# A change to a kernel

A Trainium2 kernel in raw Bass. Each change is traced through the code before it is run; then its result is given, and at the end why.

## The inputs

From the reference program:

~~~python
kernel_name = 'mk_seq_postln_d1_jaxref_r8_17b564'
~~~

The reference program's inputs, by name, type and shape:

~~~text
L0_attn_x: float32 [16, 512, 128]
L0_attn_Wz: float32 [128, 256]
L0_attn_Win: float32 [128, 648]
L0_attn_Wzg: float32 [256, 512]
L0_attn_Wout: float32 [512, 128]
L0_attn_dt_bias: float32 [8]
L0_attn_A_log: float32 [8]
L0_attn_D_param: float32 [8]
L0_ffn_P_w: float32 [64, 128]
L0_ffn_U1: float32 [12, 64]
L0_ffn_U2: float32 [12, 64]
L0_ffn_U3: float32 [12, 64]
L0_ffn_W1: float32 [12, 512, 128]
L0_ffn_W2: float32 [12, 128, 512]
L0_ffn_b2: float32 [12, 128]
~~~

## The kernel

This version passes the check below. Parts that the changes do not touch are left out, as marked.

~~~python
from contextlib import ExitStack
import numpy as np
import concourse.bass as bass
from concourse import mybir
F32 = mybir.dt.float32
F32R = mybir.dt.float32r
I32 = mybir.dt.int32
U32 = mybir.dt.uint32
ALU = mybir.AluOpType
ACT = mybir.ActivationFunctionType
AX = mybir.AxisListType
P = 128
D = 128
NB, T = 16, 512
NC = T // P
H, HD, NS = 8, 64, 64
NQ = H // 2
# ... lines 18 to 20 left out
E, TOPK = 12, 3
HID = 512
NH = HID // P
NG = E * D // T
EG = E // NG
# ... lines 26 to 28 left out
LN_EPS = 1e-5
# ... lines 30 to 39 left out
MIX_USE = {u[0]: n for n, u in enumerate(MIX_USES)}
# ... lines 41 to 44 left out
START_BANK = {(0, f"zg{q}"): q for q in range(4)}
# ... lines 46 to 48 left out
START_FREE = {(0, f"zg{q}"): ("Xd", 0, q + 1) for q in range(4)}
START_FREE.update({(0, "X2"): ("silu", 0, 1), (0, "X3"): ("silu", 0, 2), (0, "lg"): ("silu", 1, 2), (1, "X2"): ("Xd", 1, 1), (1, "X3"): ("silu", 1, 1), (1, "BC"): ("zg", 0, 1),
                   (1, "dtB"): ("zg", 0, 2), (1, "z0"): ("zg", 0, 3), (1, "z1"): ("zg", 0, 4),
                   (1, "X0"): ("BC", 1, 1), (1, "X1"): ("dt_raw", 1, 1)})
NX = 2
class Batch:
    def __init__(self, reg, off):
        self.reg, self.off = reg, off
    def prev(self):
        return Batch(self.reg, self.off - 1)
    def index(self):
        if self.reg is None:
            return self.off
        return self.reg + self.off if self.off else self.reg
# ... lines 63 to 66 left out
def layer_program(nc, x, Wz, Win, Wzg, Wout, dt_bias, A_log, D_param, P_w, U1T, U2T, U3T, W1T, W2T, b2, out):
    ctx = ExitStack()
    with ctx:
        def sb(name, shape, dt=F32):
            return ctx.enter_context(nc.sbuf_tensor(name, shape, dt))
        sb("before_lines", [P, 32])
        w1_hi, w1_lo = sb("w1_hi", [P, E, HID], F32R), sb("w1_lo", [P, E, HID], F32R)
        w2_hi, w2_lo = sb("w2_hi", [P, NH, E * D], F32R), sb("w2_lo", [P, NH, E * D], F32R)
# ... lines 75 to 78 left out
        wout = sb("wout", [P, NQ, D])
        b2_tab = sb("b2_tab", [P, NC, D], F32R)
        ident = sb("ident", [P, P])
        ident_c = ident[:, :].unsqueeze(1).to_broadcast([P, NC, P])
        strict_r = sb("strict_r", [P, P], F32R)
        x_in = sb("x_in", [P, NC, D])
        xT = sb("xT", [P, T])
        halves_at = nc.sbuf_base
        xT_hi, xT_lo = sb("xT_hi", [P, T], F32R), sb("xT_lo", [P, T], F32R)
        S_wide = nc.alloc_sbuf_tensor_at("S_wide", [P, 2, 2, NQ * HD], F32, offset=halves_at)
        BT, CT = sb("BT", [P, T]), sb("CT", [P, T])
# ... lines 90 to 93 left out
        Wt = sb("Wt", [P, 2, 2 * T])
        S, St = sb("S", [P, NC - 1, NQ * HD]), sb("St", [P, NQ * HD])
        S_last = S[:, 1:NC - 1, :]
        S_pad = [S_wide[:, 0], S_wide[:, 1], S_last]
        pw, ut = S[0:P_w.shape[0], 0, 0:D], S[0:P_w.shape[0], 0, D:2 * D]
        ctd = sb("ctd", [P, 2, T - P])
        dA_t, cum_t = sb("dA_t", [P, P]), sb("cum_t", [P, P])
        seg_b = [sb(f"seg_b{n}", [P, T]) for n in range(2)]
        zg = sb("zg", [P, NQ, T])
        dt_s = sb("dt_s", [P, 6, NC * H])
        silu = Wt[:, 0, :].rearrange("p (k t) -> p k t", k=NK)
        strict = zg[:, 0, 0:P]
        Xde = Wt[:, :, :].rearrange("p a b -> p (a b)")[:, 0:(NC - 1) * DI].rearrange("p (c n) -> p c n", c=NC - 1)
        rows, bias_rows = sb("rows", [P, P]), sb("bias_rows", [P, 2, P], F32R)
        row_b = [sb(f"row_b{n}", [P, T]) for n in range(2)]
        dw_dram = nc.dram_tensor("dw_rows", (E, T), F32, kind="Internal").ap()
        dA_dram = nc.dram_tensor("dA_rows", (H, T), F32, kind="Internal").ap()
        cum_dram = nc.dram_tensor("cum_rows", (H, T), F32, kind="Internal").ap()
        fbuf = sb("fbuf", [P, 4, T])
        x1 = fbuf[:, 0, :].rearrange("p (c d) -> p c d", c=NC)
        x1T = fbuf[:, 1, :]
        acc = sb("acc", [P, NC, D])
        acc_odd = sb("acc_odd", [P, D])
        wide = [fbuf[:, 2, :], fbuf[:, 3, :]]
        sp_hi, sp_lo = sb("sp_hi", [P, NH, T], F32R), sb("sp_lo", [P, NH, T], F32R)
# ... lines 119 to 123 left out
        dw2_new, dw2 = sb("dw2_new", [P, NC, E]), sb("dw2", [P, NC, E])
        dwpad = sb("dwpad", [P, 2, P], F32R)
        dw1_cols = dwpad[:, 0, 0:E * NC].bitcast(F32)
        dw3_cols = dwpad[:, :, B2ROW:B2ROW + 3 * NX2 * E].rearrange("p x (q c e) -> p q x c e", q=3, c=NX2)
        dw3 = fbuf[:, 3, T // 2:T // 2 + NC * E].rearrange("p (c e) -> p c e", c=NC)
        dw3_x = dw3.rearrange("p (x c) e -> p x c e", c=NX2)
        st6, mv, nrm = sb("st6", [P, NC, 6]), sb("mv", [P, NC, 2]), sb("nrm", [P, 6, NC])
        delta, a_rows = sb("delta", [P, NC, H]), sb("a_rows", [P, H, NC])
        a = a_rows[:, :, :].rearrange("p h c -> p c h")
        a_parts, a_sums = sb("a_parts", [P, 2, NC, H], F32R), sb("a_sums", [P, 2, NC, H])
        a_hi, a_lo = a_parts[:, 0], a_parts[:, 1]
# ... lines 135 to 140 stand in the diff
        bias_b, neg_a, d_b = sb("bias_b", [P, H]), sb("neg_a", [P, H]), sb("d_b", [P, H])
        xb = [ctx.enter_context(nc.psum_tensor(f"mix_bank{n}", [P, T], F32)) for n in range(NX)]
        hb = [ctx.enter_context(nc.psum_tensor(f"exp_bank{n}", [P, T], F32)) for n in range(NH)]
        rb = ctx.enter_context(nc.psum_tensor("turn_bank", [P, T], F32))
        unit = ctx.enter_context(nc.psum_tensor("unit_bank", [P, T], F32))
        prods = {}
        def product(name, n, step=1, start=0, less=0):
            prods[name] = Product(ctx.enter_context(nc.semaphore(name)), name, n, step, start, less)
        for name, n in dict(
            ps_xT=1, xT=1, xT_lo=1, ps_dtB=1, dt_raw=1, dt_v=15, dt_s=2, dt_q=1, a_split=1, ps_BC=1, BC=1,
            ps_z=NK, tanh=NK, silu=NK, silu_hi=NK, silu_lo=NK, ps_X=NC, Xd=NC, ps_zg=NQ, zg=NQ,
            ps_dA=1, dA=1, ecum=1, ps_G=1, Gm=1, ps_ends=1, end_sum=1, ends=1, end_dt=1, Xde=NC - 1,
            ps_st=2, state=NC - 2, st_tmp=NC - 2, ctd=NQ, scan=H, G_dt=H, W=H,
            ps_yw=NQ, ps_ys=NQ, gated=NQ, ps_out=1, v=1,
            ln1_v=7, ln1_s=2, x1=1, ps_x1T=1, x1T=1, ps_lg=1, lg=1, rt_v=8, rt_s=1, dw=1, ps_dwT=1, dwT=1, dw3T=1, dw3=2,
            ps_h=E - 1, ps_h_full=NH, gelu=NH,
            gelu_hi=NH, gelu_lo=NH // 2, gelu_lo_v=NH // 2, ps_b2=1, acc=1,
            ps_y=NC * NG, comb=NC * (E + 1), ln2_v=7, ln2_s=2, o=1,
        ).items():
            product(name, n)
        product("G_skip", H, 1, 1)
        product("S_zero", 1, 1, 1)
        product("S_full", 1, 1, 1)
# ... lines 164 to 171 stand in the diff
        product("x_in", 1, 16)
        product("stored", 1, 16)
        product("dw_out", 1, 16)
        product("rates_out", 2, 16)
        for n in range(2):
            product(f"row_in{n}", E // 2, 16, less=2 - n)
            product(f"seg_in{n}", H // 2, 16, 1)
            product(f"ctd_in{n}", NQ, 16)
# ... lines 180 to 186 stand in the diff
            v = (b.off - p.start) * p.n * p.step + ((p.n if k is None else k) - p.less) * p.step
            seen = waited.setdefault(id(eng), {})
            if (b.reg is None and v <= 0) or seen.get(name, -10**9) >= v:
                return
            seen[name] = v
            eng.wait_ge(p.sem, v if b.reg is None else b.reg * (p.n * p.step) + v)
            if eng is SP:
                alone(SP)
        def alone(eng):
            eng.nop(nofuse=True)
        def sig(name, ins):
            p = prods[name]
            p.done += 1
            ins.then_inc(p.sem, p.step)
        def link(eng, name, b, ins, count):
            count[0] += 1
            sig(name, ins)
            wait(eng, name, b, count[0])
        def mm3(ps, pairs, start=True, stop=True, before=lambda j: None, onto=False):
            last = None
            n = len(pairs)
            for j, (s_hi, s_lo, m_hi, m_lo) in enumerate(pairs):
                before(j)
                nc.tensor.matmul(ps, s_hi, m_hi, start=start and j == 0, stop=False, skip_group_check=onto)
                nc.tensor.matmul(ps, s_hi, m_lo, start=False, stop=False, skip_group_check=onto)
                last = nc.tensor.matmul(ps, s_lo, m_hi, start=False, stop=stop and j == n - 1, skip_group_check=onto)
            return last
# ... lines 214 to 216 left out
        def mix_bank(b, use):
            if (b.off, use) in START_BANK:
                if (b.off, use) in START_FREE:
                    name, off, k = START_FREE[b.off, use]
                    wait(nc.tensor, name, Batch(None, off), k)
                return bank_of(use, b)
            n, before = mix_number(b.off, use), None
            for i in range(max(b.off - 1, 0), b.off + 1):
                for u in MIX_USES if i else MIX_FIRST:
                    if (i, u[0]) == (b.off, use):
                        break
                    if mix_number(i, u[0]) == n and (i, u[0]) not in START_BANK and not (i < 2 and u[0] == "dwT"):
                        before = u, Batch(None, i)
# ... lines 230 to 233 left out
        def last_batch(b):
            return b.reg is None and b.off == NB - 1
        def hidden(b):
            return (2, 3, 0, 1) if last_batch(b) else range(NH)
        def first(b):
            return b.reg is None and b.off == 0
        def bank_of(use, b):
            if (b.off, use) in START_BANK:
                return (hb + [rb] + xb)[START_BANK[b.off, use]]
            return xb[mix_number(b.off, use)]
        tok = lambda c: slice(c * P, (c + 1) * P)
        PE, DVE, AC, PO, SP = nc.tensor, nc.vector, nc.scalar, nc.gpsimd, nc.sync
# ... lines 246 to 249 left out
        def round_rest(n, src, hi, lo):
            DVE.tensor_copy(hi, src).then_inc(sems["chain"], 1)
            DVE.wait_ge(sems["chain"], n)
            DVE.tensor_tensor(lo, src, hi.bitcast(F32), ALU.subtract).then_inc(sems["cast"], 1)
        def setup(eng):
            if eng is SP:
# ... lines 256 to 259 left out
                SP.dma_start(neg_a[:, :], A_log.partition_broadcast(P)).then_inc(sems["decay_par"], 16)
                SP.dma_start(d_b[:, :], D_param.partition_broadcast(P)).then_inc(sems["decay_par"], 16)
                SP.dma_start(st_wzg, Wzg.rearrange("(k p) n -> p k n", p=P)).then_inc(sems["wzg"], 16)
                SP.wait_ge(sems["pad"], 5)
                SP.dma_start(dA_dram.rearrange("h (c t) -> (h c) t", t=P), cum_t[0:H * NC, :]).then_inc(sems["zero"], 16)
                SP.dma_start(pw, P_w[:, :]).then_inc(sems["small"], 16)
                for r, u in enumerate((U1T, U2T, U3T)):
                    SP.dma_start(ut[:, r * E:(r + 1) * E], u[:, :]).then_inc(sems["small"], 16)
                load_w(SP, range(RING))
                SP.dma_start(acc[:, :, :], x_rows(Batch(None, 1))).then_inc(sems["x_first"], 16)
            if eng is PO:
                PO.memset(ident[:, :], 0.0).then_inc(sems["ident"], 1)
# ... lines 272 to 277 stand in the diff
                PO.memset(BT[:, :], 0.0).then_inc(sems["pad"], 1)
                PO.memset(cum_t[:, :], 0.0).then_inc(sems["pad"], 1)
                for m in (one[:, :], strict):
                    PO.memset(m, 1.0).then_inc(sems["masks"], 1)
                PO.memset(dwpad[:, :, :].bitcast(F32), 0.0).then_inc(sems["masks"], 1)
                PO.iota(iota_i[:, :], pattern=[[1, E]], base=0, channel_multiplier=0).then_inc(sems["masks"], 1)
                PO.wait_ge(sems["masks"], 4)
                PO.affine_select(out=strict, in_=strict, compare_op=ALU.is_gt, fill=0.0, base=0,
                                 pattern=[[-1, P]], channel_multiplier=1).then_inc(sems["masks"], 1)
            if eng is DVE:
                DVE.wait_ge(sems["win"], 16)
                DVE.wait_ge(sems["pad"], 1)
# ... lines 290 to 292 left out
            if eng is PE:
                PE.wait_ge(sems["ident"], 2)
            if eng is AC:
                AC.preload_act_table_set(LOG_EXP)
                AC.wait_ge(sems["pad"], 5)
        def setup_z(eng):
# ... lines 299 to 302 left out
            if eng is PE:
                PE.wait_ge(sems["cast"], 1)
                PE.wait_ge(sems["wbdt"], 2)
        def setup_masks(eng):
            if eng is DVE:
                DVE.wait_ge(sems["masks"], 5)
                DVE.wait_ge(sems["ident"], 2)
                DVE.tensor_copy(strict_r[:, :], strict)
                DVE.tensor_copy(one_r[:, :], one[:, :]).then_inc(sems["cast"], 1)
                DVE.tensor_copy(iota_e[:, :], iota_i[:, :]).then_inc(sems["cast"], 1)
                DVE.tensor_copy(unit[:, :].rearrange("p (c t) -> p c t", c=NC), ident_c).then_inc(sems["cast"], 1)
                DVE.wait_ge(sems["decay_par"], 48)
        def setup_zg(eng):
# ... lines 316 to 318 left out
            if eng is DVE:
                DVE.wait_ge(sems["wzg_hi"], 1)
                DVE.scalar_tensor_tensor(wzg_lo[:, :, :], st_wzg, 0.5, wzg_hi[:, :, :].bitcast(F32),
                                         ALU.mult, ALU.subtract).then_inc(sems["cast"], 1)
                DVE.wait_ge(sems["cast"], NCAST)
# ... lines 324 to 327 left out
        late_stage = [acc[:, :, :].rearrange("p c d -> p (c d)"), x_in[:, :, :].rearrange("p c d -> p (c d)"),
                      seg_b[0][:, :], seg_b[1][:, :], x1T]
        def w_tile(k):
            if k < E:
                return W1T[:, k, :], w1_hi[:, k, :], w1_lo[:, k, :]
            kc, g = divmod(k - E, NG)
            cols = slice(g * T, (g + 1) * T)
            return W2T[kc * P:(kc + 1) * P, cols], w2_hi[:, kc, cols], w2_lo[:, kc, cols]
# ... lines 336 to 360 left out
        def split_w(eng, ks):
            for k in ks:
                _, hi, lo = w_tile(k)
                at, landed, n = w_stage(k)
                if k < NHP:
                    if eng is DVE:
                        DVE.wait_ge(landed, n)
                        DVE.tensor_copy(hi, at).then_inc(sems["w_hi_v"], 1)
                        DVE.wait_ge(sems["w_hi_v"], k + 1)
                elif eng is AC:
                    AC.wait_ge(landed, n)
                    AC.copy(hi, at).then_inc(sems["w_hi"], 1)
                if eng is (DVE if on_dve(k) else PO):
                    if k >= NHP:
                        eng.wait_ge(sems["w_hi"], k - NHP + 1)
                    eng.tensor_tensor(lo, at, hi.bitcast(F32), ALU.subtract).then_inc(sems["w_lo1" if on_dve(k) else "w_lo0"], 1)
        def load_b2(eng):
            if eng is PO:
                wait(PO, "state", Batch(None, 0))
                PO.memset(St[:, :], 0.0).then_inc(sems["b2_zero"], 1)
            if eng is SP:
                SP.wait_ge(sems["b2_zero"], 1)
                for part in range(3):
                    for c in range(NX2):
                        at = B2ROW + (part * NX2 + c) * E
                        SP.dma_start(St[at:at + E, c * D:(c + 1) * D], b2[:, :]).then_inc(sems["b2_in"], 16)
        def split_b2():
            lo = slice(B2LO, P)
# ... lines 389 to 394 left out
            DVE.tensor_tensor(St[lo, :], St[lo, :], both(lo)[:, 0].bitcast(F32), ALU.subtract).then_inc(sems["b2_cut"], 1)
# ... lines 396 to 399 left out
        def first_weights_ready(eng, k=N1 - 1):
# ... lines 401 to 408 left out
        def neg_a_ready(eng):
            if eng is AC:
                AC.wait_ge(sems["decay_par"], 48)
                AC.activation(neg_a[:, :], neg_a[:, :], ACT.Exp).then_inc(sems["alog"], 1)
            if eng is DVE:
                DVE.wait_ge(sems["alog"], 1)
                DVE.tensor_scalar(neg_a[:, :], neg_a[:, :], -1.0, None, ALU.mult).then_inc(sems["neg_a"], 1)
            if eng in (PO, DVE):
                eng.wait_ge(sems["neg_a"], 1)
        def router_product(eng):
            if eng is PE:
                PE.wait_ge(sems["small"], 16 * 4)
                PE.wait_ge(sems["pad"], 5)
                wait(PE, "Xd", Batch(None, 0), 1)
                PE.matmul(hb[0][:, 0:NR * E], pw, ut[:, 0:NR * E], start=True, stop=True).then_inc(sems["ps_r"], 1)
            if eng is DVE:
                DVE.wait_ge(sems["ps_r"], 1)
                DVE.tensor_copy(router[:, :], hb[0][:, 0:NR * E]).then_inc(sems["router"], 1)
        def mix_x(eng, b, early=False, parts=(0, 1)):
# ... lines 428 to 466 left out
        def mix_step(eng, b, on=PO, table=True, parts=(0, 1)):
# ... lines 468 to 535 left out
        def mix_z(eng, b, ks=range(NK)):
# ... lines 537 to 550 left out
        def mix_silu_split(eng, b, on=PO, ks=range(NK)):
            for k in ks:
                if eng is AC:
                    wait(AC, "silu", b, k + 1)
                    wait(AC, "ps_y", b.prev().prev())
# ... lines 556 to 560 left out
        def mix_X(eng, b, cs, on=DVE):
# ... lines 562 to 569 left out
        def mix_zg(eng, b, ns=range(NQ)):
            for q in ns:
# ... lines 572 to 576 left out
                if eng is AC:
                    wait(AC, "ps_zg", b, q + 1)
                    wait(AC, "ps_out", b.prev())
                    sig("zg", AC.copy(zg[:, q, :], bank_of(f"zg{q}", b)[:, :]))
        R1 = slice(0, H * NC)
        def mix_rates(eng, b, start=True):
# ... lines 583 to 746 left out
        def mix_decay(eng, b, h):
# ... lines 748 to 765 left out
            if eng is PO:
                wait(PO, "scan", b, h + 1)
                wait(PO, "G_dt" if first(b) else "G_skip", b, h + 1)
                sig("W", PO.tensor_tensor(W, W, Gh[h % 2][:, :, :].rearrange("p c t -> p (c t)"), ALU.mult))
        def mix_from_start(eng, b, q):
            if eng is DVE:
                wait(DVE, f"ctd_in{q % 2}", b, 2 * (q // 2 + 1))
                wait(DVE, "BC", b)
                sig("ctd", DVE.tensor_tensor(ctd[:, q % 2, :], ctd[:, q % 2, :], CT[:, P:T], ALU.mult))
        def skip_tables(eng):
            if eng is PO:
                PO.wait_ge(sems["decay_par"], 48)
                for n in range(2):
                    PO.tensor_tensor(row_b[n][:, :].rearrange("p (h t) -> p h t", h=NC),
                                     ident_c,
                                     d_b[:, n * NC:(n + 1) * NC].unsqueeze(2).to_broadcast([P, NC, P]),
                                     ALU.mult).then_inc(sems["diag"], 1)
        def mix_y_skip(eng, b, q):
            if eng is PE:
# ... lines 785 to 787 left out
                for c in range(NC):
                    for j in range(2):
                        h = 2 * q + j
                        PE.matmul(ps[j * HD:(j + 1) * HD, tok(c)], Xd[:, c, h * HD:(h + 1) * HD],
                                  row_b[h // NC][:, tok(h % NC)], start=(c == 0), stop=False)
        def mix_y_within(b, q, opens):
            ps = mix_bank(b, f"y{q}") if opens else bank_of(f"y{q}", b)
            wait(PE, "W", b, 2 * q + 2)
            for c in range(NC):
                for j in range(2):
                    h = 2 * q + j
                    at = j * T + c * P
                    last = PE.matmul(ps[j * HD:(j + 1) * HD, tok(c)], Xd[:, c, h * HD:(h + 1) * HD],
                                     Wt[:, q % 2, at:at + P], start=False, stop=not opens and c == NC - 1)
            sig("ps_yw", last)
        def mix_y_carried(b, q, opens):
# ... lines 804 to 810 left out
            for c in range(1, NC):
                for j in range(2):
                    n = slice(j * NS, (j + 1) * NS) if first(b) else slice(0, P)
                    state = (S[n, c - 1] if first(b) else S_pad[c - 1][:, j])[:, q * HD:(q + 1) * HD]
                    last = PE.matmul(ps[j * HD:(j + 1) * HD, tok(c)], state,
# ... lines 816 to 825 left out
        def mix_y(eng, b, q):
            if eng is SP and q + 2 < NQ:
                start_row(b, q + 2)
            if eng is DVE:
                wait(DVE, "ps_yw", b, q + 1)
                wait(DVE, "ps_ys", b, q + 1)
                wait(DVE, "zg", b, q + 1)
                sig("gated", DVE.tensor_tensor(zg[:, q, :], bank_of(f"y{q}", b)[:, :], zg[:, q, :], ALU.mult))
        def mix_out(eng, b):
            if eng is PE:
                ps = mix_bank(b, "out")
                for q in range(NQ):
                    wait(PE, "gated", b, q + 1)
                    for c in range(NC):
                        last = PE.matmul(ps[:, tok(c)], zg[:, q, tok(c)], wout[:, q, :], start=(q == 0 and c == 0),
                                         stop=(q == NQ - 1 and c == NC - 1))
                sig("ps_out", last)
            if eng is DVE:
                wait(DVE, "ps_out", b)
                wait(DVE, "x_in", b)
                sig("v", DVE.tensor_tensor(x_in[:, :, :], bank_of("out", b)[:, :].rearrange("p (c d) -> p c d", c=NC),
                                           x_in[:, :, :], ALU.add))
        def norm_stats(eng, b, pre, src, cs=range(NC)):
            veps, lnv, r0 = (nrm[:, k, cs[0]:cs[-1] + 1] for k in range(3))
            if eng is DVE:
                n = [0]
                for c in cs:
                    last = DVE.bn_stats(st6[:, c, :], src[:, c, :])
                link(DVE, pre + "_v", b, last, n)
                alone(DVE)
                for c in cs:
                    last = DVE.bn_aggr(mv[:, c, :], st6[:, c, :])
                link(DVE, pre + "_v", b, last, n)
                sig(pre + "_v", DVE.tensor_scalar(veps, mv[:, cs[0]:cs[-1] + 1, 1], LN_EPS, None, ALU.add))
# ... lines 860 to 867 stand in the diff
            veps, lnv, r0, t0, t1, rstd = (nrm[:, k, cs[0]:cs[-1] + 1] for k in range(6))
            if eng is DVE:
# ... lines 870 to 877 stand in the diff
                for c in cs:
                    last = DVE.tensor_scalar(dst[:, c, :], src[:, c, :], mv[:, c, 0:1], rstd[:, c - cs[0]:c - cs[0] + 1],
                                             ALU.subtract, ALU.mult)
                sig(done, last)
                wait(DVE, done, b)
        def route_norm(eng, b):
            route_stats(eng, b)
            route_scale(eng, b)
        def route_stats(eng, b, table=True):
            if eng is DVE:
                wait(DVE, "v", b)
            norm_stats(eng, b, "ln1", x_in)
            if eng is AC and table:
                AC.preload_act_table_set(LOG_EXP)
            norm_root(eng, b, "ln1")
        def route_scale(eng, b):
            norm_apply(eng, b, "ln1", x_in, x1, "x1", lambda: wait(DVE, "acc", b.prev()))
        def route_transpose(eng, b):
            if eng is PE:
                wait(PE, "x1", b)
                wait(PE, "acc", b.prev())
                for c in range(NC):
                    last = PE.transpose(rb[:, tok(c)], x1[:, c, :], ident[:, :])
                sig("ps_x1T", last)
            if eng is AC:
                wait(AC, "ps_x1T", b)
                wait(AC, "ps_lg", b.prev())
                sig("x1T", AC.copy(x1T, rb[:, :]))
        def route_logits(eng, b, on=AC):
            if eng is PE:
                wait(PE, "x1T", b)
                ps = mix_bank(b, "lg")
                for c in range(NC):
                    last = PE.matmul(ps[:, c * P:c * P + NR * E], x1T[:, tok(c)], router[:, :], start=True, stop=True)
                sig("ps_lg", last)
            if eng is on:
# ... lines 914 to 917 left out
                sig("lg", (AC.copy if on is AC else DVE.tensor_copy)(lg[:, :, :].rearrange("p (c r) e -> p c (r e)", c=NC),
                                  bank_of("lg", b)[:, :].rearrange("p (c n) -> p c n", c=NC)[:, :, 0:NR * E]))
        def route_weights(eng, b):
            NGR = NC * NR
            wide3 = [P, NGR, E]
            if eng is DVE:
# ... lines 924 to 929 left out
                link(DVE, "rt_v", b, last, n)
# ... lines 931 to 933 left out
                link(DVE, "rt_v", b, last, n)
                link(DVE, "rt_v", b, DVE.tensor_tensor(lg[:, :, :], lg[:, :, :], mx[:, :, 0:1].to_broadcast(wide3),
                                                       ALU.subtract), n)
# ... lines 937 to 939 left out
                link(DVE, "rt_v", b, last, n)
                link(DVE, "rt_v", b, DVE.tensor_tensor(hot[:, 0], hot[:, 0], hot[:, 1], ALU.add), n)
                link(DVE, "rt_v", b, DVE.tensor_tensor(hot[:, 0], hot[:, 0], hot[:, 2], ALU.add), n)
                wait(DVE, "rt_s", b)
                link(DVE, "rt_v", b, DVE.tensor_tensor(lg[:, :, :], lg[:, :, :], hot[:, 0], ALU.mult), n)
                link(DVE, "rt_v", b, DVE.tensor_reduce(ssum[:, :], lg[:, :, :], AX.X, ALU.add), n)
# ... lines 946 to 950 left out
                for r, dst in ((2, dw3), (0, dw1_cols.rearrange("p (e c) -> p c e", c=NC)), (1, dw2_new[:, :, :])):
                    last = DVE.tensor_tensor(dst, lv[:, :, r, :], rv[:, :, r:r + 1].to_broadcast([P, NC, E]), ALU.mult)
# ... lines 953 to 960 left out
                sig("dwr", DVE.tensor_tensor(dw3_cols[:, 1].bitcast(F32), dw3_x, dw3_cols[:, 0].bitcast(F32), ALU.subtract))
# ... lines 962 to 965 left out
        def spread_weight(eng, b, e):
            if eng is PE:
                PE.wait_ge(sems["dw0"], 1)
                if e < 2:
                    wait(PE, "zg", Batch(None, 1), e + 2)
                else:
                    wait(PE, "scan", b)
                for c in range(NC):
                    last = PE.transpose(spread_bank[e][:, tok(c)], dw1_cols[:, e * NC + c:e * NC + c + 1].to_broadcast([P, P]), ident[:, :])
                last.then_inc(sems["spread"], 1)
            if eng is AC:
                AC.wait_ge(sems["spread"], e + 1)
                AC.copy(wide[0], spread_bank[e][:, :]).then_inc(sems["weight0"], 1)
        def weigh_hidden(b, hcs):
            DVE.wait_ge(sems["weight0"], 1)
            wait(DVE, "ps_h", b, 1)
            for hc in hcs:
                DVE.tensor_tensor(hb[hc][:, :], hb[hc][:, :], wide[0], ALU.mult).then_inc(sems["scaled"], 1)
        def weigh_input(b, e):
            DVE.wait_ge(sems["spread"], e + 1)
            wait(DVE, "dwr", b)
            if e == 2:
                DVE.wait_ge(sems["scaled"], NH)
            ins = DVE.tensor_tensor(wide[e % 2], spread_bank[e][:, :], x1T, ALU.mult)
# ... lines 990 to 993 left out
        def first_split(eng, b, e):
            at, src = (e + 2) % NH, wide[1] if e else rb[:, :]
            if eng is AC:
# ... lines 997 to 999 left out
                sig("xw_hi", AC.copy(sp_hi[:, at, :], src))
            if eng is DVE:
                wait(DVE, "xw_hi", b, e + 2)
                sig("xw_lo", DVE.tensor_tensor(sp_lo[:, at, :], src, sp_hi[:, at, :].bitcast(F32), ALU.subtract))
        def route_rows(eng, b):
            if eng is PE:
# ... lines 1006 to 1010 left out
                ps = mix_bank(b, "dwT") if first(b) else mix_bank(Batch(b.reg, b.off + 1), "dwT")
                alone(PE)
                for n in range(2):
                    last = PE.transpose(ps[:, tok(n)], dwpad[:, n, :].bitcast(F32), ident[:, :])
                sig("ps_dwT", last)
            if eng is AC:
                wait(AC, "ps_dwT", b)
                wait(AC, "dw_out", b.prev())
                sig("dwT", AC.copy(rows[0:E * NC, :], bank_of("dwT", b)[0:E * NC, 0:P]))
                wait(AC, "ps_b2", b.prev())
                sig("dw3T", AC.copy(bias_rows[:, :, :], bank_of("dwT", b)[:, 0:2 * P].rearrange("p (x t) -> p x t", x=2)))
# ... lines 1022 to 1033 left out
        def expert_row(eng, b, e):
            if eng is DVE and first(b) and e == 2:
                weigh_input(b, e)
            elif eng is DVE:
# ... lines 1038 to 1042 left out
                sig("xw", DVE.tensor_tensor(wide[e % 2], rb[:, :], row_b[e % 2][:, :], ALU.mult))
# ... lines 1044 to 1046 left out
        def in_halves(b, e):
            if last_batch(b) and e == 0:
                return xT_hi[:, :], xT_lo[:, :]
            return sp_hi[:, (e + 2) % NH, :], sp_lo[:, (e + 2) % NH, :]
        def expert_split(eng, b, e, parts=(0, 1)):
            hi, lo = in_halves(b, e)
            early = slice(0, (NC - 1) * P)
            pieces = ((1, early), (2, tok(NC - 1))) if e == 0 else ((e + 2, slice(0, T)),)
            for k, (n, cols) in enumerate(pieces):
                if k not in parts:
                    continue
                if eng is AC:
                    wait(AC, "xw", b, e + 1)
                    if last_batch(b) and e == 0:
                        wait(AC, "ps_X", b)
                    else:
                        wait(AC, "ps_y", b.prev(), (NC - 1) * NG if cols == early else None)
                    if e >= 4:
                        wait(AC, "ps_h", b, e - 3)
                    elif e >= 2 and (b.reg is not None or b.off < NB - 1):
                        wait(AC, "ps_zg", Batch(b.reg, b.off + 1))
                    sig("xw_hi", AC.copy(hi[:, cols], wide[e % 2][:, cols]))
                on = DVE if first(b) and e in LO_E else PO
                if eng is on:
                    wait(on, "xw_hi", b, n)
                    sig("xw_lo", on.tensor_tensor(lo[:, cols], wide[e % 2][:, cols], hi[:, cols].bitcast(F32),
                                                  ALU.subtract))
        def expert_in(eng, b, e):
            if eng is PE:
                hi, lo = in_halves(b, e)
                wait(PE, "xw_lo", b, e + 2)
                for hc in hidden(b) if e == E - 1 else range(NH):
                    if e == 0:
                        m = NC * NG - NH + hc
                        wait(PE, "comb", b.prev(), m // NG * (E + 1) + (m % NG + 1) * EG)
                    if first(b) and e == 0:
                        wait(PE, *(("Xd", Batch(None, 1), 3), ("Xd", Batch(None, 1), 3), ("Xd", Batch(None, 1), 4), ("lg", b))[hc])
                    if first(b) and e == 1:
                        PE.wait_ge(sems["scaled"], hc + 1)
                    w = slice(hc * P, (hc + 1) * P)
                    last = mm3(hb[hc][:, :], [(w1_hi[:, e, w], w1_lo[:, e, w], hi, lo)],
                               start=(e == 0), stop=(e == E - 1 or first(b) and e == 0), onto=first(b) and e > 0)
                    if e == E - 1:
                        sig("ps_h_full", last)
                if e < E - 1:
                    sig("ps_h", last)
# ... lines 1093 to 1104 stand in the diff
                        wait(AC, "xw_hi", b)
                        wait(AC, "xw_lo", b)
# ... lines 1107 to 1116 stand in the diff
                        wait(DVE, "gelu_hi", b, i + 1)
                        sig("gelu_lo_v", DVE.tensor_tensor(*lo))
# ... lines 1119 to 1124 stand in the diff
                wait(PE, "xw", b)
                for n in range(2):
                    cols = slice(n * NX2 * D, (n + 1) * NX2 * D)
                    last = PE.matmul(rb[:, cols], bias_rows[:, n, :],
                                     b2_tab[:, n * NX2:(n + 1) * NX2, :].rearrange("p c d -> p (c d)"), start=True, stop=True)
                sig("ps_b2", last)
            if eng is DVE:
                wait(DVE, "ps_b2", b)
                wait(DVE, "stored", b.prev())
                DVE.tensor_copy(dw2[:, :, :], dw2_new[:, :, :])
                sig("acc", DVE.tensor_tensor(acc[:, :, :], rb[:, :].rearrange("p (c d) -> p c d", c=NC), x1, ALU.add))
                wait(DVE, "acc", b)
        def expert_out(eng, b, c, gs=range(NG)):
# ... lines 1138 to 1144 stand in the diff
                        before = m - NH
                        wait(PE, "comb", b, before // NG * per + (before % NG + 1) * EG)
                    w = slice(g * T, (g + 1) * T)
                    def gelu_ready(k):
                        if m == 0:
                            wait(PE, ("gelu_lo", "gelu_lo_v")[k % 2], b, k // 2 + 1)
                    sig("ps_y", mm3(hb[hidden(b)[m % NH]][:, :],
                                    [(sp_hi[:, k, tok(c)], sp_lo[:, k, tok(c)], w2_hi[:, k, w], w2_lo[:, k, w])
                                     for k in hidden(b)], before=gelu_ready))
                if eng is DVE:
                    wait(DVE, "ps_y", b, m + 1)
                    for s in range(EG):
                        e = g * EG + s
                        n = c * per + e
                        ps, w, dst = hb[hidden(b)[m % NH]][:, s * D:(s + 1) * D], dw2[:, c, e:e + 1], (acc[:, c, :], acc_odd[:, :])[e % 2]
                        if e >= 2:
                            wait(DVE, "comb", b, n - 1)
                        if e == 1:
                            sig("comb", DVE.tensor_scalar(dst, ps, w, None, ALU.mult))
                        else:
                            sig("comb", DVE.scalar_tensor_tensor(dst, ps, w, dst, ALU.mult, ALU.add))
            if eng is DVE and NG - 1 in gs:
                wait(DVE, "comb", b, (c + 1) * per - 1)
                sig("comb", DVE.tensor_tensor(acc[:, c, :], acc[:, c, :], acc_odd[:, :], ALU.add))
                wait(DVE, "comb", b, (c + 1) * per)
        def expert_norm_stats(eng, b):
            if eng is DVE:
                wait(DVE, "comb", b)
            norm_stats(eng, b, "ln2", acc)
        def expert_norm(eng, b):
            norm_apply(eng, b, "ln2", acc, acc, "o", lambda: None)
            store(eng, b)
        def store(eng, b):
            if eng is SP:
                wait(SP, "o", b)
                sig("stored", SP.dma_start(out_rows(b), acc[:, :, :]))
        def store_end(eng, b, pre, cs):
            if eng is SP:
                wait(SP, pre + "_o", b)
                cs = slice(cs[0], cs[-1] + 1)
                sig(pre + "_stored", SP.dma_start(out_rows(b)[:, cs, :], acc[:, cs, :]))
# ... lines 1186 to 1191 left out
        def body(eng, b, front_next, norm_before=True):
            p, nxt = b.prev(), Batch(b.reg, b.off + 1)
# ... lines 1194 to 1200 left out
            elif eng is PE:
# ... lines 1202 to 1205 left out
            if norm_before:
# ... lines 1207 to 1211 left out
                norm_root(eng, p.prev(), "ln2")
# ... lines 1213 to 1216 left out
            if not norm_before and eng is AC:
                wait(AC, "xw", p, 3)
                AC.copy(unit[:, :].rearrange("p (c t) -> p c t", c=NC), ident_c).then_inc(sems["unit"], 1)
# ... lines 1220 to 1342 left out
        def start_pe(b, nxt):
# ... lines 1344 to 1350 left out
            PE.wait_ge(sems["cast"], 3)
# ... lines 1352 to 1356 left out
            PE.wait_ge(sems["masks"], 5)
            PE.wait_ge(sems["cast"], 4)
# ... lines 1359 to 1366 left out
            PE.wait_ge(sems["router"], 1)
            PE.wait_ge(sems["cast"], NCAST)
# ... lines 1369 to 1404 left out
        def start_dve(b, nxt):
# ... lines 1406 to 1414 left out
            DVE.wait_ge(sems["zero"], 16)
# ... lines 1416 to 1534 left out
        def start_sp(b, nxt):
            load_w(SP, range(RING, RING + 2))
            SP.wait_ge(sems["zero"], 16)
# ... lines 1538 to 1566 left out
        def mixture_alone(eng, b):
            ahead = [4]
            expert_split(eng, b, 1)
            expert_in(eng, b, 0)
            expert_prep(eng, b, 2)
            expert_in(eng, b, 1)
            expert_prep(eng, b, 3)
            experts(eng, b, [2, 3], ahead)
            expert_norm_stats(eng, b.prev())
            if eng is AC:
                AC.preload_act_table_set(LOG_EXP)
            norm_root(eng, b.prev(), "ln2")
# ... lines 1579 to 1602 stand in the diff
            first_two = Batch(None, 0), Batch(None, 1)
            if eng is PE:
                start_pe(*first_two)
            elif eng is DVE:
                start_dve(*first_two)
            elif eng is AC:
                start_act(*first_two)
            elif eng is PO:
                start_pool(*first_two)
            else:
                start_sp(*first_two)
            body(eng, Batch(None, 1), True, norm_before=False)
            for i in range(2, NB - 1):
                body(eng, Batch(None, i), True)
            body(eng, Batch(None, NB - 1), False)
# ... lines 1618 to 1623 stand in the diff
        @block.sync
        def _(eng):
            program(SP)
        @block.tensor
        def _(eng):
            program(PE)
        @block.vector
        def _(eng):
# ... lines 1632 to 1638 left out
        for p in prods.values():
            written = 1 if p.name.startswith("end") and p.start else 3 if p.name != "x_in" else 2
            count = p.done + p.less
            assert count % p.n == 0 and count // p.n >= written, (p.name, p.done, p.n)
def kernel(L0_attn_x, L0_attn_Wz, L0_attn_Win, L0_attn_Wzg, L0_attn_Wout, L0_attn_dt_bias, L0_attn_A_log,
# ... lines 1644 to 1648 left out
    arrays = dict(
        x=lay(L0_attn_x), Wz=lay(L0_attn_Wz), Win=lay(L0_attn_Win), Wzg=lay(L0_attn_Wzg), Wout=lay(L0_attn_Wout),
        dt_bias=lay(L0_attn_dt_bias), A_log=lay(L0_attn_A_log), D_param=lay(L0_attn_D_param), P_w=lay(L0_ffn_P_w),
        U1T=lay(np.asarray(L0_ffn_U1).T), U2T=lay(np.asarray(L0_ffn_U2).T), U3T=lay(np.asarray(L0_ffn_U3).T),
# ... lines 1653 to 1658 left out
    res = nc.dram_tensor("result", (NB, T, D), F32, kind="ExternalOutput").ap()
# ... lines 1660 to 1662 left out
~~~

## The check

Each version is built for the chip and then run in the instruction-level simulator with its race detector on. The run must end, and the outputs must be finite and agree with the reference within bounds. A version can fail by a data race, a semaphore race, a deadlock, NaN or inf, wrong values, a read of memory that it has not written, or a refusal by the build. The simulator fills memory that was never written with NaN and refuses most reads of bytes that still belong to an earlier tile. The race detector takes semaphore waits and drains, with what follows from them, as order. Queue order serves between TensorE's matmuls and transposes, except in the row-tile case below; on another engine it does not order a compute instruction's write after an earlier compute instruction's read, whatever the distance. It also counts as data races, when nothing orders them, two engines on one PSUM bank and 32-partition quadrant, reads included; two matmuls from different row tiles of one tiling mode into one bank and quadrant; and two Pool instructions in which different Q7 cores both read or both write the same 16 partitions, the cores being counted from each operand's start partition. A wait on an engine's compute instruction covers its earlier compute instructions. Most reads of SBUF or PSUM bytes last written under another tensor's name are refused, padding included.

## Change 1, to the kernel above

~~~diff
--- before.py
+++ after.py
@@ -135,6 +135,7 @@
         ends = sb("ends", [P, (NC - 1) * H])
         total = sb("total", [P, NC * NQ])
         wbdt = sb("wbdt", [P, NS + H])
+        eps = sb("eps", [P, 1])
         one, one_r = sb("one", [P, 1]), sb("one_r", [P, 1], F32R)
         router = sb("router", [P, NR * E])
         iota_i, iota_e = sb("iota_i", [P, E], I32), sb("iota_e", [P, E])
@@ -164,8 +165,8 @@
         product("xw", E, less=2)
         product("xw_hi", E + 1, less=1)
         product("xw_lo", E + 1, less=1)
-        for part in ("endA", "endB"):
-            product(part + "_v", 7, 1, NB - 1)
+        for part, steps in (("endA", 7), ("endC", 6), ("endB", 6)):
+            product(part + "_v", steps, 1, NB - 1)
             product(part + "_s", 2, 1, NB - 1)
             product(part + "_o", 1, 1, NB - 1)
             product(part + "_stored", 1, 16, NB - 1)
@@ -180,7 +181,7 @@
         sems = {n: ctx.enter_context(nc.semaphore("set_" + n)) for n in
                 ("win", "wz", "wzg", "wbdt", "small", "decay_par", "ring0", "ring1", "ring2", "ring3",
                  "late0", "late1", "late2", "late3", "late4", "diag", "seg0", "seg1", "seg2", "seg3", "b2_zero", "b2_in", "b2_cut", "wout", "x_first", "dw0", "spread", "weight0", "scaled", "xw1", "unit", "wzg_hi", "w_hi", "w_hi_v", "w_lo0", "w_lo1",
-                 "ident", "masks", "cast", "chain", "alog", "neg_a", "ps_r", "router", "pad", "zero")}
+                 "ident", "eps", "end_hi", "end_hi_s", "end_lo", "half", "masks", "cast", "chain", "alog", "neg_a", "ps_r", "router", "pad", "zero")}
         waited = {}
         def wait(eng, name, b, k=None):
             p = prods[name]
@@ -272,6 +273,7 @@
                 PO.wait_ge(sems["ident"], 1)
                 PO.affine_select(out=ident[:, :], in_=ident[:, :], compare_op=ALU.not_equal, fill=1.0, base=0,
                                  pattern=[[-1, P]], channel_multiplier=1).then_inc(sems["ident"], 1)
+                PO.memset(eps[:, :], LN_EPS).then_inc(sems["eps"], 1)
                 PO.memset(wbdt[:, :], 0.0).then_inc(sems["pad"], 1)
                 PO.memset(ut, 0.0).then_inc(sems["pad"], 1)
                 PO.memset(rows[:, :], 0.0).then_inc(sems["pad"], 1)
@@ -860,8 +862,13 @@
         def norm_root(eng, b, pre, cs=range(NC)):
             veps, lnv, r0 = (nrm[:, k, cs[0]:cs[-1] + 1] for k in range(3))
             if eng is AC:
-                wait(AC, pre + "_v", b, 3)
-                sig(pre + "_s", AC.activation(lnv, veps, ACT.Ln))
+                if pre.startswith("end"):
+                    AC.wait_ge(sems["eps"], 1)
+                    wait(AC, pre + "_v", b, 2)
+                    sig(pre + "_s", AC.activation(lnv, mv[:, cs[0]:cs[-1] + 1, 1], ACT.Ln, bias=eps[:, :]))
+                else:
+                    wait(AC, pre + "_v", b, 3)
+                    sig(pre + "_s", AC.activation(lnv, veps, ACT.Ln))
                 wait(AC, pre + "_s", b, 1)
                 sig(pre + "_s", AC.activation(r0, lnv, ACT.Exp, scale=-0.5))
         def norm_apply(eng, b, pre, src, dst, done, before_write, cs=range(NC)):
@@ -870,8 +877,11 @@
                 n = [3]
                 wait(DVE, pre + "_v", b, 3)
                 wait(DVE, pre + "_s", b)
-                link(DVE, pre + "_v", b, DVE.tensor_tensor(t0, r0, r0, ALU.mult), n)
-                link(DVE, pre + "_v", b, DVE.tensor_tensor(t1, t0, veps, ALU.mult), n)
+                if len(cs) == 1:
+                    link(DVE, pre + "_v", b, DVE.scalar_tensor_tensor(t1, r0, r0, veps, ALU.mult, ALU.mult), n)
+                else:
+                    link(DVE, pre + "_v", b, DVE.tensor_tensor(t0, r0, r0, ALU.mult), n)
+                    link(DVE, pre + "_v", b, DVE.tensor_tensor(t1, t0, veps, ALU.mult), n)
                 link(DVE, pre + "_v", b, DVE.tensor_scalar(t0, t1, -0.5, 1.5, ALU.mult, ALU.add), n)
                 link(DVE, pre + "_v", b, DVE.tensor_tensor(rstd, r0, t0, ALU.mult), n)
                 before_write()
@@ -1093,12 +1103,10 @@
         def expert_gelu(eng, b, part=range(NH)):
             for i in part:
                 k = hidden(b)[i]
-                g = zg[:, k, :] if last_batch(b) else wide[k % 2]
+                g = wide[k % 2]
                 if eng is AC:
                     wait(AC, "ps_h_full", b, i + 1)
-                    if last_batch(b):
-                        wait(AC, "ps_out", b)
-                    elif i >= 2:
+                    if i >= 2:
                         wait(AC, "gelu_hi", b, i - 1)
                         wait(AC, ("gelu_lo", "gelu_lo_v")[i % 2], b, i // 2)
                     else:
@@ -1107,10 +1115,7 @@
                     sig("gelu", AC.activation(g, hb[k][:, :], ACT.Gelu))
                 lo = (sp_lo[:, k, :], g, sp_hi[:, k, :].bitcast(F32), ALU.subtract)
                 if eng is DVE:
-                    if last_batch(b) and i < NH - 1:
-                        wait(DVE, "ps_h", b, E - 2 if i < 2 else E - 1)
-                    else:
-                        wait(DVE, "ps_h_full", b)
+                    wait(DVE, "ps_h_full", b)
                     wait(DVE, "gelu", b, i + 1)
                     sig("gelu_hi", DVE.tensor_copy(sp_hi[:, k, :], g))
                     if i % 2:
@@ -1119,6 +1124,83 @@
                 if eng is PO and i % 2 == 0:
                     wait(PO, "gelu_hi", b, i + 1)
                     sig("gelu_lo", PO.tensor_tensor(*lo))
+        def last_gelu(eng, b):
+            order = hidden(b)
+            for i, k in enumerate(order):
+                g, hi, lo = zg[:, k, :], sp_hi[:, k, :], sp_lo[:, k, :]
+                if eng is AC:
+                    wait(AC, "ps_h_full", b, i + 1)
+                    wait(AC, "ps_out", b)
+                    sig("gelu", AC.activation(g, hb[k][:, :], ACT.Gelu))
+                    if i == NH - 1:
+                        wait(AC, "gelu", b)
+                        AC.copy(hi, g).then_inc(sems["end_hi_s"], 1)
+                if eng is DVE:
+                    if i < NH - 1:
+                        wait(DVE, "ps_h", b, E - 2 if i < 2 else E - 1)
+                        wait(DVE, "gelu", b, i + 1)
+                        DVE.tensor_copy(hi, g).then_inc(sems["end_hi"], 1)
+                        DVE.wait_ge(sems["end_hi"], i + 1)
+                    else:
+                        wait(DVE, "ps_h_full", b)
+                        DVE.wait_ge(sems["end_hi_s"], 1)
+                    DVE.tensor_tensor(lo, g, hi.bitcast(F32), ALU.subtract).then_inc(sems["end_lo"], 1)
+        def first_last_out(b):
+            order, cols = hidden(b), slice(0, T)
+            ps = hb[order[0]][:, :]
+            wait(PE, "gelu", b, 1)
+            def high(i):
+                k = order[i]
+                if i < NH - 1:
+                    PE.wait_ge(sems["end_hi"], i + 1)
+                else:
+                    PE.wait_ge(sems["end_hi_s"], 1)
+                PE.matmul(ps, sp_hi[:, k, tok(0)], w2_hi[:, k, cols], start=i == 0, stop=False)
+                PE.matmul(ps, sp_hi[:, k, tok(0)], w2_lo[:, k, cols], start=False, stop=False)
+            def low(i):
+                k = order[i]
+                PE.wait_ge(sems["end_lo"], i + 1)
+                return PE.matmul(ps, sp_lo[:, k, tok(0)], w2_hi[:, k, cols], start=False, stop=i == NH - 1)
+            high(0)
+            high(1)
+            low(0)
+            low(1)
+            high(2)
+            low(2)
+            high(3)
+            sig("ps_y", low(3))
+        def last_out(eng, b):
+            c, g, n = NC - 1, NG - 1, (NC - 1) * (E + 1) + (NG - 1) * EG
+            m = c * NG + g
+            banks = hb[hidden(b)[m % NH]], rb
+            if eng is PE:
+                wait(PE, "comb", b, (m - NH) // NG * (E + 1) + ((m - NH) % NG + 1) * EG)
+                wait(PE, "acc", b)
+                for half in range(2):
+                    w = slice(g * T + half * 2 * D, g * T + (half + 1) * 2 * D)
+                    last = mm3(banks[half][:, 0:2 * D],
+                               [(sp_hi[:, k, tok(c)], sp_lo[:, k, tok(c)], w2_hi[:, k, w], w2_lo[:, k, w])
+                                for k in hidden(b)])
+                    if half == 0:
+                        last.then_inc(sems["half"], 1)
+                    else:
+                        sig("ps_y", last)
+            if eng is DVE:
+                DVE.wait_ge(sems["half"], 1)
+                for s, dst in ((0, acc[:, c, :]), (1, acc_odd[:, :])):
+                    e = g * EG + s
+                    wait(DVE, "comb", b, n + s - 1)
+                    sig("comb", DVE.scalar_tensor_tensor(dst, banks[0][:, s * D:(s + 1) * D], dw2[:, c, e:e + 1], dst,
+                                                         ALU.mult, ALU.add))
+                wait(DVE, "comb", b, n + 2)
+                sig("comb", DVE.tensor_tensor(acc[:, c, :], acc[:, c, :], acc_odd[:, :], ALU.add))
+                wait(DVE, "ps_y", b)
+                for s in (2, 3):
+                    e = g * EG + s
+                    wait(DVE, "comb", b, n + s + 1)
+                    sig("comb", DVE.scalar_tensor_tensor(acc[:, c, :], banks[1][:, (s - 2) * D:(s - 1) * D], dw2[:, c, e:e + 1],
+                                                         acc[:, c, :], ALU.mult, ALU.add))
+                wait(DVE, "comb", b)
         def expert_b2(eng, b):
             if eng is PE:
                 wait(PE, "dw3T", b)
@@ -1138,7 +1220,9 @@
             per = E + 1
             for g in gs:
                 m = c * NG + g
-                if eng is PE:
+                if eng is PE and m == 0 and last_batch(b):
+                    first_last_out(b)
+                elif eng is PE:
                     if m < NH:
                         wait(PE, "gelu", b, m + 1)
                     else:
@@ -1579,24 +1663,29 @@
             experts(eng, b, [4, 5], ahead)
             expert_norm(eng, b.prev())
             experts(eng, b, range(6, E), ahead)
-            expert_gelu(eng, b)
+            last_gelu(eng, b)
             expert_b2(eng, b)
             if eng is AC:
                 AC.preload_act_table_set(LOG_EXP)
-            for c in range(NC - 1):
-                expert_out(eng, b, c)
-            most, rest = range(NC - 1), range(NC - 1, NC)
-            expert_out(eng, b, NC - 1, range(1))
-            norm_stats(eng, b, "endA", acc, most)
-            norm_root(eng, b, "endA", most)
-            expert_out(eng, b, NC - 1, range(1, 2))
-            norm_apply(eng, b, "endA", acc, acc, "endA_o", lambda: None, most)
-            store_end(eng, b, "endA", most)
-            expert_out(eng, b, NC - 1, range(2, NG))
-            norm_stats(eng, b, "endB", acc, rest)
-            norm_root(eng, b, "endB", rest)
-            norm_apply(eng, b, "endB", acc, acc, "endB_o", lambda: None, rest)
-            store_end(eng, b, "endB", rest)
+            expert_out(eng, b, 0)
+            expert_out(eng, b, 1)
+            norm_stats(eng, b, "endA", acc, (0, 1))
+            norm_root(eng, b, "endA", (0, 1))
+            expert_out(eng, b, 2, range(1))
+            norm_end(eng, b, "endA", (0, 1))
+            expert_out(eng, b, 2, range(1, NG))
+            norm_stats(eng, b, "endC", acc, (2,))
+            norm_root(eng, b, "endC", (2,))
+            expert_out(eng, b, 3, range(1))
+            norm_end(eng, b, "endC", (2,))
+            expert_out(eng, b, 3, range(1, NG - 1))
+            last_out(eng, b)
+            norm_stats(eng, b, "endB", acc, (3,))
+            norm_root(eng, b, "endB", (3,))
+            norm_end(eng, b, "endB", (3,))
+        def norm_end(eng, b, pre, cs):
+            norm_apply(eng, b, pre, acc, acc, pre + "_o", lambda: None, cs)
+            store_end(eng, b, pre, cs)
         def program(eng):
             waited[id(eng)] = {}
             setup(eng)
@@ -1618,6 +1707,7 @@
             mixture_alone(eng, Batch(None, NB - 1))
             if eng is SP:
                 wait(SP, "endA_stored", Batch(None, NB - 1))
+                wait(SP, "endC_stored", Batch(None, NB - 1))
                 wait(SP, "endB_stored", Batch(None, NB - 1))
         product("dwr", 1)
         block = ctx.enter_context(nc.Block())
~~~

### Trace

1. Hunks in order.
- New SBUF `eps` [P,1].
- Products: endA_v 7, endC_v 6, endB_v 6, each with `_s`, `_o`, `_stored`, start NB-1.
- New semaphores eps, end_hi, end_hi_s, end_lo, half.
- Pool memsets `eps`.
- `norm_root`: end parts take Ln of `mv[..,1]` with bias `eps` after `_v` 2; writes `nrm`.
- `norm_apply`: single chunk fuses t0, t1 into one `scalar_tensor_tensor`.
- `expert_gelu` loses its last-batch branches.
- New `last_gelu`, `first_last_out`, `last_out`: zg, sp_hi, sp_lo, hb, rb, acc, acc_odd.
- `expert_out` m==0 of the last batch calls `first_last_out`.
- `mixture_alone` tail in three parts: (0,1), (2,), (3,).
- SP also waits on endC_stored.

Constants: NC=4, NH=4, NG=3, EG=4, per=13, hidden=(2,3,0,1) at b=15.

2. Counts and asserts. endC_v: 2 links and veps give 3; apply gives t1, t0, rstd: 6, equal to n. endA_v with two chunks gives 7. ps_y in the last batch: c=0,1,2 give 9, m=9 and m=10 give 2, `last_out` 1: 12. comb: 39, then 4+4, then 2+1+2: 52. gelu: 4. gelu_hi, gelu_lo and gelu_lo_v lose one whole batch, so `count % p.n == 0` holds. No later batch waits on them; `gelu_ready` waits only at m==0, which is now `first_last_out`. Nine semaphores are added (five plus endC's four); the total is not formed here, and the Trainium skill's "Trainium Kernel Development and Optimization" gives 256 per core.

3. `eps`. Written by Pool, `AC.wait_ge(sems["eps"], 1)` precedes each read. It has its own semaphore, so the `pad` count of 5 is unchanged. A [P,1] bias pointer is legal on ScalarE.

4. Ln reading `mv` after `_v`≥2. Increment 2 sits on the last `bn_aggr`, which covers the earlier ones. Who next writes `mv` columns? endA uses 0,1; endC 2; endB 3, so the parts do not overlap. Is `lnv` written too early? Earlier users of `nrm` (ln2 of b-1, ln1) on DVE precede the awaited `bn_aggr`; earlier ACT reads of `nrm[:,1]` were awaited by DVE through `_s` in those applies, which precede too. The concurrent veps write goes to `nrm[:,0]`, which ACT no longer reads here. DVE reads veps after `wait(DVE, pre+"_v", b, 3)`.

5. Fused op: t1=(r0*r0)*veps with [P,1] operands, scalar r0 as fp32 pointer, all from partition 0. The value equals the two-step form. The waits `_v` 3 and `_s` precede it.

6. `last_gelu`, WAR on sp slots. `in_halves` puts expert e in slot (e+2)%4: e=8→2, e=9→3, e=10→0, e=11→1. i=0,1 write slots 2,3 after ps_h≥10 (experts 0..9); i=2 writes slot 0 after ps_h≥11 (expert 10). i=3 writes slot 1 on ACT after ps_h_full≥4, the last matmul of e=11. DVE lo for i=3 waits ps_h_full 4 and end_hi_s. The earlier writes of those slots by `expert_split` were consumed by those same matmuls. ACT copy reads g after `wait(AC,"gelu",b)`=4. DVE's read of g at i=3 follows through end_hi_s. AC.copy into an F32R slot has the operand types of `expert_split`'s copy. Order holds for every slot.

7. `first_last_out`. ps=hb[2]; the ACT Gelu read of hb[2] is i=0, closed by `wait(PE,"gelu",b,1)`. Gelu i=1..3 read hb[3], hb[0], hb[1], other banks. Start is set only on the first matmul of high(0); twelve matmuls cover hi·hi, hi·lo, lo·hi for four k. end_hi reaches 1,2,3 and end_lo 1..4 in DVE order. Later m read all slots behind end_lo 4 on PE. m=1..3 wait gelu m+1 before overwriting their banks.

8. Deadlock? PE order: experts, `expert_b2`, `first_last_out`. DVE order: `last_gelu`, `expert_b2` acc. PE's `expert_b2` waits dw3T and xw, not `last_gelu`; DVE's `last_gelu` needs ps_h, ps_h_full, gelu, end_hi_s, which come from earlier PE and ACT work. ACT norm_root waits on eps, on its own `_s` and on DVE stats placed earlier in DVE order. PE's comb waits look back four groups. No cycle forms.

9. `last_out` PE. c=3, g=2, m=11, n=39+8=47. banks = hb[hidden[3]]=hb[1], and rb. Wait comb: m-4=7, 7//3*13+(1+1)*4=34, the reads of m=7 in hb[1]. rb: DVE's read in `expert_b2` is closed by `wait(PE,"acc",b)`. Other rb readers of the last batch: `expert_row` xw, awaited by PE in `expert_b2`, and ACT's x1T copy in `route_transpose`, awaited by PE in `route_logits`. The last batch has no front for a next one. Columns w=1024..1280 and 1280..1536 are experts 8,9 and 10,11. Each half opens its own bank with start=True. DVE reads hb[1] after half≥1 while PE writes rb: different banks. Moving size 256 with F32R appears in `expert_b2`'s NX2*D columns, where NX2 is left out; St width 256 suggests 2.

10. `last_out` DVE. comb numbering for c=3: e gives 40+e. e=6 writes acc as 46, e=7 writes acc_odd as 47. s=0 waits 46: acc ready, becomes 48. s=1 waits 47: acc_odd ready, becomes 49. Add waits n+2=49, becomes 50. s=2 waits 50, becomes 51; s=3 waits 51, becomes 52; final wait 52. ps_y 12 precedes reads of rb. Sum: acc holds evens 0..8, odds 1..9 added, then 10, 11. All twelve experts are counted.

11. Stats placement. endA stats after c=1: `wait comb 26` ended `expert_out`. endC after c=2: comb 39. endB after 52. The in-place apply writes acc[:,c] after rstd links, which follow the `bn_stats` link. acc_odd: c=2 e=1 overwrite follows the comb-26 wait. `store_end` slices (0,2), (2,3), (3,4), each behind its `_o`; DVE writes only other chunks while the DMA reads. Tuples support `cs[0]`, `cs[-1]`, `len`. st6 columns are disjoint among the parts.

12. Semaphore races. end_hi, end_lo have one engine each; end_hi_s, half, eps one increment. ps_y stays on PE alone, comb on DVE alone. Product offsets with start 15 give v=k times the step for b.off=15. Exp/Ln table is preloaded after the Gelus and the copy.

13. Removed waits. The ps_out wait and the ps_h waits moved into `last_gelu`. The `xw_hi`/`xw_lo` waits guarded `wide`, which the last batch's Gelu does not use. Non-last batches keep their former branch.

14. Weighing. No step ended in a fault. The riskiest new access is the second half of `last_out` writing rb, closed by `wait(PE,"acc",b)` and read after `wait(DVE,"ps_y",b)`; next is ACT's write of sp_hi slot 1, closed by ps_h_full 4. Residual risk lies in the semaphore total and in unprinted lines. The forecast is a pass.

Verdict before the run: it passes the check (chance of passing: 82 in 100).

### Result

The version passed the check. It also gave the right result on a Trainium2 chip.

## Why change 1 passed

A near version failed with a data race:

~~~text
PsumBankConflict: PSUM bank conflict (core 0): DVE READ(exp_bank1) and the earlier PE WRITE(exp_bank1) both use PSUM bank 3, partitions 0-31, and nothing orders them: the earlier instruction is PE instruction #7117 and engine DVE is only synchronized with PE instructions through #7105.
Prior Instruction I-10096 :  PE Matmult out=[dt.float32@exp_bank1_set+256:[[512, 128], [1, 256]]] in=[dt.float32r@w2_hi_set+2816:[[6144, 128], [1, 256]], dt.float32r@sp_lo_set+896:[[2048, 128], [1, 128]]] start_tensor_calc=False stop_tensor_calc=True tile_size=(128, 128) tile_position=(0, 0)  update:S[ps_y]++1
[cut]
~~~

From that version to this one:

~~~diff
--- before.py
+++ after.py
@@ -1173,10 +1173,11 @@
             c, g, n = NC - 1, NG - 1, (NC - 1) * (E + 1) + (NG - 1) * EG
             m = c * NG + g
-            bank = hb[hidden(b)[m % NH]]
+            banks = hb[hidden(b)[m % NH]], rb
             if eng is PE:
                 wait(PE, "comb", b, (m - NH) // NG * (E + 1) + ((m - NH) % NG + 1) * EG)
+                wait(PE, "acc", b)
                 for half in range(2):
                     w = slice(g * T + half * 2 * D, g * T + (half + 1) * 2 * D)
-                    last = mm3(bank[:, half * 2 * D:(half + 1) * 2 * D],
+                    last = mm3(banks[half][:, 0:2 * D],
                                [(sp_hi[:, k, tok(c)], sp_lo[:, k, tok(c)], w2_hi[:, k, w], w2_lo[:, k, w])
                                 for k in hidden(b)])
@@ -1190,5 +1191,5 @@
                     e = g * EG + s
                     wait(DVE, "comb", b, n + s - 1)
-                    sig("comb", DVE.scalar_tensor_tensor(dst, bank[:, s * D:(s + 1) * D], dw2[:, c, e:e + 1], dst,
+                    sig("comb", DVE.scalar_tensor_tensor(dst, banks[0][:, s * D:(s + 1) * D], dw2[:, c, e:e + 1], dst,
                                                          ALU.mult, ALU.add))
                 wait(DVE, "comb", b, n + 2)
@@ -1198,5 +1199,5 @@
                     e = g * EG + s
                     wait(DVE, "comb", b, n + s + 1)
-                    sig("comb", DVE.scalar_tensor_tensor(acc[:, c, :], bank[:, s * D:(s + 1) * D], dw2[:, c, e:e + 1],
+                    sig("comb", DVE.scalar_tensor_tensor(acc[:, c, :], banks[1][:, (s - 2) * D:(s - 1) * D], dw2[:, c, e:e + 1],
                                                          acc[:, c, :], ALU.mult, ALU.add))
                 wait(DVE, "comb", b)
~~~

The easiest place to break is `last_out`, where DVE starts on the first half behind `DVE.wait_ge(sems["half"], 1)` while PE still computes the second. The deciding rule is in the Trainium skill's "PSUM — Partial Sum Buffer": two engines on one bank and quadrant collide even at different columns, with an error and wrong reads. The check counts this as a race.

The near version put both halves in `hb[hidden(b)[m % NH]]`. With m=11 and order (2,3,0,1) that is hb[1], `exp_bank1`. The message matches. I-10096 writes `exp_bank1_set+256`, 256 columns, and updates `ps_y`, so it is the last matmul of half 1. DVE is synchronized only through #7105, and #7117 minus #7105 is 12, the 3 matmuls times 4 chunks of that half. The message is cut before the DVE instruction; the only reads of that bank between the `half` wait and `wait(DVE, "ps_y", b)` are the `scalar_tensor_tensor` of s=0 and of s=1. In `expert_out`, the reads of a bank are protected by `wait(DVE, "ps_y", b, m + 1)`, which covers the whole group.

The passing version has `banks = hb[...], rb`, so half 1 lands in `turn_bank`. `wait(PE, "acc", b)` orders that write after DVE's read of rb in `expert_b2`, and `wait(DVE, "ps_y", b)` precedes the new reads of rb. The wait on comb 34 just before it already covers that read, since DVE issues comb 34 after `acc` and a wait on an engine's compute instruction covers its earlier compute instructions. No run with half 1 in rb and without the `acc` wait is shown.

The trace in hindsight. Step 9 decided it: it placed the halves in hb[1] and rb, noted that DVE reads hb[1] while PE writes another bank, and closed rb with `wait(PE,"acc",b)`. Recounted: m=11, n=47, the comb wait 34, comb 48 to 52, ps_y 12, nine new semaphores. Step 9 guessed NX2=2 from the width of `St`, the definition being left out, and its statement that the last batch has no front rests on the unprinted body. Step 4 relied on the unprinted place of the ln1 apply, step 6 on the unprinted `experts`. The pass settles the open semaphore total of step 2 and the 256-column F32R moving operand.

To carry over. When a matmul group is split so that VectorE reads the first part while TensorE writes the second, check that the two parts sit in different PSUM banks, not just different columns. Check too that a borrowed bank's last reader is awaited before the write.
